# A change to a kernel

A Trainium2 kernel in raw Bass. Each change is traced through the code before it is run; then its result is given, and at the end why.

## The inputs

From the reference program:

~~~python
kernel_name = 'mk_conv_preact_d4_conv_nhwc128_e787d1'
~~~

The reference program's inputs, by name, type and shape:

~~~text
x: float32 [2, 128, 128, 128]
L0_conv_Wq: float32 [128, 128]
L0_conv_bq: float32 [128]
L0_conv_Wk: float32 [128, 128]
L0_conv_bk: float32 [128]
L0_conv_Wv: float32 [128, 128]
L0_conv_bv: float32 [128]
L0_conv_Wp: float32 [128, 128]
L0_conv_bp: float32 [128]
L0_conv_bias_table: float32 [2209, 4]
L1_conv_w1: float32 [128, 128, 16, 2]
L1_conv_w2: float32 [128, 128, 16, 2]
L1_conv_ff_w0: float32 [128, 512]
L1_conv_ff_b0: float32 [512]
L1_conv_ff_w1: float32 [512, 128]
L1_conv_ff_b1: float32 [128]
L1_conv_ln_g: float32 [128]
L1_conv_ln_b: float32 [128]
L2_conv_Wf: float32 [128, 128]
L2_conv_bf: float32 [128]
L2_conv_Wi: float32 [128, 128]
L2_conv_bi: float32 [128]
L2_conv_Wd: float32 [128, 128]
L2_conv_bd: float32 [128]
L2_conv_A_real: float32 [64, 7, 7]
L2_conv_A_imag: float32 [64, 7, 7]
L2_conv_B_real: float32 [64, 7, 7]
L2_conv_B_imag: float32 [64, 7, 7]
L3_conv_W_in: float32 [512, 128]
L3_conv_conv_w: float32 [256, 1, 3, 3]
L3_conv_conv_b: float32 [256]
L3_conv_x_proj_w: float32 [4, 40, 256]
L3_conv_dt_proj_w: float32 [4, 256, 8]
L3_conv_dt_proj_b: float32 [4, 256]
L3_conv_A_logs: float32 [1024, 16]
L3_conv_Ds: float32 [1024]
L3_conv_ln_w: float32 [256]
L3_conv_ln_b: float32 [256]
L3_conv_W_out: float32 [128, 256]
~~~

## The kernel

This version passes the check below. Parts that the changes do not touch are left out, as marked.

~~~python
from contextlib import ExitStack
import numpy as np
import concourse.bass as bass
from concourse import mybir
F32 = mybir.dt.float32
FR = mybir.dt.float32r
BF16 = mybir.dt.bfloat16
ALU = mybir.AluOpType
ACT = mybir.ActivationFunctionType
B, HW, C = 2, 128, 128
L = HW * HW
EPS = 1e-5
class Eng:
    def __init__(self, eng):
        self.eng, self.past = eng, {}
    def wait_ge(self, sem, n):
        if n > self.past.get(sem.name, 0):
            self.eng.wait_ge(sem, n)
            self.past[sem.name] = n
# ... lines 20 to 25 left out
    def sems(self, n):
        return [self.sem() for _ in range(n)]
    def buf(self, name, *shape, dt=F32, parts=128):
        n = int(np.prod(shape))
        t = self.ctx.enter_context(self.nc.sbuf_tensor(f"{self.name}_{name}", [parts, n], dt))
        a = t[:, :]
        if len(shape) == 2:
            a = a.rearrange("p (a b) -> p a b", a=shape[0])
        elif len(shape) == 3:
            a = a.rearrange("p (a b c) -> p a b c", a=shape[0], b=shape[1])
        elif len(shape) == 4:
            a = a.rearrange("p (a b c d) -> p a b c d", a=shape[0], b=shape[1], c=shape[2])
        return a
    def bufs(self, k, name, *shape, dt=F32, parts=128):
        return [self.buf(f"{name}{i}", *shape, dt=dt, parts=parts) for i in range(k)]
# ... lines 41 to 44 left out
        def _(e):
            e.sem_clear(range(nums[0], nums[-1] + 1))
# ... lines 47 to 79 left out
        nc.vector.scalar_tensor_tensor(out=d["nb"], in0=sm[:, 0:2], scalar=-1.0, in1=d["rs"],
                                       op0=ALU.mult, op1=ALU.mult).then_inc(s, 1)
def first_stats(nc, pool, ps, d, I):
    with ExitStack() as ctx:
        ph = Phase(nc, pool, ctx, "st")
# ... lines 85 to 90 left out
            def _(e):
                sp = Eng(e)
                for n in range(8):
                    sp.wait_ge(done, n - 3)
                    e.dma_start(x[n % 4], I["x"][:, n // 4, (n % 4) * 4096:(n % 4 + 1) * 4096]).then_inc(xs[n % 4], 16)
                    if n == 3:
                        for c in ("grp", "ident", "avg"):
                            e.dma_start(d[c], I[c]).then_inc(consts, 16)
            @block.vector
            def _(e):
                v = Eng(e)
                for n in range(8):
                    v.wait_ge(xs[n % 4], 16 * (n // 4 + 1))
                    b, q = n // 4, n % 4
                    for j in range(8):
                        at = (q * 8 + j) * 6
                        t = nc.vector.bn_stats(d["stats"][:, b, at:at + 6], x[q][:, j * 512:(j + 1) * 512])
                    t.then_inc(done, 1)
                v.wait_ge(done, 8)
                norm.aggregate(v, d["stats"])
                norm.on_dve(v)
            @block.tensor
            def _(e):
                pe = Eng(e)
                pe.wait_ge(consts, 48)
                norm.on_pe(pe)
            @block.scalar
            def _(e):
                norm.on_act(Eng(e))
    clear(nc, pool)
NO = 8
def l0_order():
    order = []
# ... lines 124 to 170 left out
    order = l0_order()
    sl_no, sl_end, ends = {}, [], {"a": 0, "v": 0}
    for kind, x in order:
        if kind in ("k", "v", "q", "s0", "s1"):
# ... lines 175 to 183 left out
        ph = Phase(nc, pool, ctx, "l0")
        w3, wp, rel, bv4 = ph.buf("w3", 3, 128), ph.buf("wp", 128), ph.buf("rel", 2, 4, 1024), ph.buf("bv4", 6)
        raw = ph.bufs(NO, "raw", 8, 72)
# ... lines 187 to 193 left out
        slot = [ps[:, 2 * i:2 * i + 2, :] for i in range(2)]
        PTp, Ob = [ps[:, 4 + i, :] for i in range(2)], [ps[:, 6 + i, :] for i in range(2)]
        w_ld, rel_ld, w_ok, b_mm, b_ok = ph.sems(5)
        x_ld, out_st = ph.sems(NO), ph.sems(2)
        x_nrm, sl_mm, sl_act, sl_dve, nm_done, e_done, pt_mm, pt_a, pt_d = ph.sems(9)
# ... lines 199 to 202 left out
            def _(e):
                sp = Eng(e)
                for j, n in enumerate("qkv"):
                    e.dma_start(w3[:, j, :], I["w" + n]).then_inc(w_ld, 16)
                e.dma_start(wp, I["wp"]).then_inc(w_ld, 16)
                e.dma_start(bv4[:, 0:4], I["b0"]).then_inc(w_ld, 16)
                for kind, x in order:
                    if kind == "load":
                        b, hf, o = x // 36, x // 18 % 2, x % 18
                        r0 = 1 if o == 0 else 119 if o == 17 else 8 * o - 8
                        if x >= NO:
                            sp.wait_ge(x_nrm, x - NO + 1)
                            sp.wait_ge(res, 4 * last_row(x - NO) + 4)
                        src = xin[:, b, :].rearrange("p (r c) -> p r c", c=128)
                        e.dma_start(raw[x % NO], src[:, r0:r0 + 8, 56 * hf:56 * hf + 72]).then_inc(x_ld[x % NO], 16)
                        if x == 3:
                            e.dma_start(rel, I["rel"].rearrange("p (a b c) -> p a b c", a=2, b=4)).then_inc(rel_ld, 16)
                    elif kind == "res" and x % 4 == 3:
                        row = x // 4
                        b, hf, wi = row // 16, row // 8 % 2, row % 8
                        sp.wait_ge(res, x + 1)
                        dst = xout[:, b, :].rearrange("p (r c) -> p r c", c=128)
                        e.dma_start(dst[:, wi * 16:wi * 16 + 16, 64 * hf:64 * hf + 64],
                                    outb[row % 2]).then_inc(out_st[row % 2], 16)
                for i in range(2):
                    sp.wait_ge(out_st[i], 16 * 16)
# ... lines 229 to 247 left out
                            t = nc.gpsimd.tensor_scalar(dst, sr, d["rs"][:, b:b + 1], d["nb"][:, b:b + 1], ALU.mult, ALU.add)
# ... lines 249 to 316 left out
                                t = nc.tensor.transpose(PTp[g4][:, g * 128:(g + 1) * 128], Pb[x % 4][:, c:c + 128], d["ident"])
# ... lines 318 to 442 left out
    order, mp_no = [], {}
# ... lines 444 to 450 left out
def layer1(nc, pool, ps, d, I, xin, xout):
    steps, mp_no = l1_steps()
    mp = lambda f, N: 64 * (N // 32) + mp_no[f, N % 32] + 1
    with ExitStack() as ctx:
        ph = Phase(nc, pool, ctx, "l1")
# ... lines 456 to 466 left out
        bank = [ps[:, i, :] for i in range(8)]
        c_ld, w_ld, ff_ld = ph.sems(3)
        x_ld, xr_ld, out_st = ph.sems(4), ph.sems(4), ph.sems(3)
        xa, xv, xt_mm, x_cp, d_mm, f_ev, g_mm, ga, gd, gp_mm, gt_cp, i_mm, i_ev = ph.sems(13)
        h1_mm, h1a, h1v, h2_mm, h2_ev, mp_mm, mp_fr, sq_done, sd_done, y_dv, add, st = ph.sems(12)
        norm = Norm(nc, ph, d, ps)
        with nc.Block() as block:
# ... lines 474 to 506 left out
            def _(e):
                pl = Eng(e)
                for N in range(64):
                    pl.wait_ge(y_dv, 3 * N + 3)
                    pl.wait_ge(xr_ld[N % 4], 16 * (N // 4 + 1))
                    pl.wait_ge(st, N - 2)
                    pl.wait_ge(out_st[N % 3], 16 * (N // 3))
                    nc.gpsimd.tensor_tensor(outr[N % 3], yr[N % 2], xr[N % 4], ALU.add).then_inc(add, 1)
            @block.tensor
            def _(e):
# ... lines 517 to 538 left out
                for b in range(B):
                    for dr in range(2):
                        idx = 2 * b + dr
                        for g in range(32):
                            G = 32 * idx + g
                            need = 4 * b + (4 if dr else g // 8 + 1)
# ... lines 545 to 610 left out
            def _(e):
                act = Eng(e)
                for b in range(B):
                    for q in range(4):
                        act.wait_ge(x_ld[q], 16 * (b + 1))
                        part = xf[:, q * 4096:q * 4096 + 2048]
                        nc.scalar.activation(part, part, ACT.Identity, bias=d["nb"][:, b:b + 1],
                                             scale=d["rs"][:, b:b + 1]).then_inc(xa, 1)
# ... lines 619 to 637 left out
                    for f, n in steps:
                        N = 32 * b + n
                        if f == "f1":
                            for m in range(3):
                                act.wait_ge(h1_mm, 4 * N + m + 1)
                                act.wait_ge(h2_mm, N - 1)
                                nc.scalar.activation(h1r[N % 2][:, m, :], bank[(4 * n + m) % 3], ACT.Relu,
                                                     bias=sm[:, m:m + 1]).then_inc(h1a, 1)
                        elif f == "f2":
# ... lines 647 to 649 left out
                            nc.scalar.activation(h2r[N % 2], bank[3 + n % 2], ACT.Identity,
                                                 bias=sm[:, 4:5]).then_inc(h2_ev, 1)
# ... lines 652 to 667 left out
                        nc.vector.tensor_scalar(part, part, d["rs"][:, b:b + 1], d["nb"][:, b:b + 1], ALU.mult,
                                                ALU.add).then_inc(xv, 1)
# ... lines 670 to 733 left out
def layer2(nc, pool, ps, d, I, xin, xout):
    N = 512
    NC = L // N
    at = lambda names, n, name: len(names) * n + names.index(name) + 1
    A_, E_, P_, V_ = ((lambda n, name, t=t: at(t, n, name)) for t in (L2_ACT, L2_PE, L2_POOL, L2_DVE))
    with ExitStack() as ctx:
        ph = Phase(nc, pool, ctx, "l2")
# ... lines 741 to 749 left out
        bank = [ps[:, i, :] for i in range(8)]
        c_ld, k_cp, pk_mm, pk_cp, act_s, pe_s, dve_s, pool_s, mv_a, mv_mm = ph.sems(10)
        bas_ld, xc_ld, xp_ld, res_ld, out_st = (ph.sems(2) for _ in range(5))
# ... lines 753 to 756 left out
        with nc.Block() as block:
            @block.sync
            def _(e):
                sp = Eng(e)
                def load(n):
                    s, i, sl = sets[n % 2], n % 2, slice(n * N, (n + 1) * N)
                    if n >= 2:
                        sp.wait_ge(dve_s, V_(n - 2, "st1"))
                        sp.wait_ge(pool_s, P_(n - 2, "o"))
                        sp.wait_ge(act_s, A_(n - 2, "xp1"))
                        sp.wait_ge(pe_s, E_(n - 2, "e1"))
                    e.dma_start(s["bas"], I["basis"][:, sl]).then_inc(bas_ld[i], 16)
                    e.dma_start(s["xc"], xin[:, :, sl]).then_inc(xc_ld[i], 16)
                    for o, x in halves(s["xp"], xin, n):
                        e.dma_start(o, x).then_inc(xp_ld[i], 16)
                    for o, x in halves(s["res"], xin, n):
                        e.dma_start(o, x).then_inc(res_ld[i], 16)
                e.dma_start(WG.rearrange("p a b -> p (a b)"), I["wg"]).then_inc(c_ld, 16)
                e.dma_start(bg, I["bg"]).then_inc(c_ld, 16)
                e.dma_start(kern.rearrange("p a b -> p (a b)"), I["kern"]).then_inc(c_ld, 16)
                load(0)
                for n in range(NC):
                    if n + 1 < NC:
                        load(n + 1)
                    sp.wait_ge(pool_s, P_(n, "o"))
                    for o, x in halves(outs[n % 2], xout, n):
                        e.dma_start(x, o).then_inc(out_st[n % 2], 16)
                for i in range(2):
                    sp.wait_ge(out_st[i], 64 * NC // 2)
            @block.tensor
            def _(e):
                pe = Eng(e)
                pe.wait_ge(c_ld, 48)
# ... lines 790 to 797 left out
                for n in range(NC):
                    s, i = sets[n % 2], n % 2
                    pe.wait_ge(bas_ld[i], 16 * (n // 2 + 1))
                    for j, w in enumerate((kern[:, 0, :], nk[:, 0, :], kern[:, 1, :], nk[:, 1, :])):
# ... lines 802 to 804 left out
                        nc.tensor.matmul(bank[j], w, s["bas"], start=True, stop=True).then_inc(pe_s, 1)
# ... lines 806 to 827 left out
            def _(e):
                act = Eng(e)
                for n in range(NC):
# ... lines 831 to 835 left out
                    for b in range(B):
                        nc.scalar.activation(s["xc"][:, b, :], s["xc"][:, b, :], ACT.Identity, bias=d["nb"][:, b:b + 1],
                                             scale=d["rs"][:, b:b + 1]).then_inc(act_s, 1)
                    for j, nm in enumerate(("Ar", "Ai")):
                        act.wait_ge(pe_s, E_(n, nm))
                        nc.scalar.activation(s["q2"][:, j, :], bank[j], ACT.Square).then_inc(act_s, 1)
# ... lines 842 to 844 left out
                    for k, gn in enumerate(("f0", "f1", "g0", "g1")):
                        act.wait_ge(pe_s, E_(n, gn))
                        nc.scalar.activation(s[gn[0]][:, k % 2, :], bank[4 + (6 * n + k) % 4], ACT.Sigmoid,
                                             bias=bg[:, k:k + 1]).then_inc(act_s, 1)
                    for h in range(2):
                        act.wait_ge(pe_s, E_(n, ("e0", "e1")[h]))
                        nc.scalar.activation(s["e"][:, h, :], bank[4 + (6 * n + 4 + h) % 4], ACT.Abs,
                                             bias=bg[:, 4 + h:5 + h]).then_inc(act_s, 1)
# ... lines 853 to 855 left out
                    nc.scalar.activation(s["e"], s["e"], ACT.Exp, scale=-1.0).then_inc(act_s, 1)
                    act.wait_ge(act_s, A_(n, "ex"))
                    nc.scalar.activation(s["e"], s["e"], ACT.Ln, bias=1.0).then_inc(act_s, 1)
                    act.wait_ge(xp_ld[i], 64 * (n // 2 + 1))
                    act.wait_ge(pk_cp, 1)
                    for h in range(2):
                        nc.scalar.activation(s["xp"][:, h, :], s["xp"][:, h, :], ACT.Identity, bias=pk[:, 2 * h + 1:2 * h + 2],
                                             scale=pk[:, 2 * h:2 * h + 1]).then_inc(act_s, 1)
                norm.on_act(act)
            @block.gpsimd
            def _(e):
# ... lines 867 to 871 left out
                for n in range(NC):
# ... lines 873 to 899 left out
                    pl.wait_ge(dve_s, V_(n, "r1"))
# ... lines 901 to 905 left out
            def _(e):
# ... lines 907 to 921 left out
                v.wait_ge(c_ld, 48)
                nc.vector.tensor_copy(nk[0:64, :, :], kern[0:64, 2:4, :])
                nc.vector.tensor_scalar(nk[64:128, :, :], kern[64:128, 2:4, :], -1.0, None, ALU.mult).then_inc(k_cp, 1)
                v.wait_ge(pk_mm, 1)
                nc.vector.tensor_copy(pk, bank[0][:, 0:4]).then_inc(pk_cp, 1)
                nc.vector.tensor_scalar(bg[:, 0:2], bg[:, 0:2], 2.0, None, ALU.add).then_inc(k_cp, 1)
                M, A, S = ALU.mult, ALU.add, ALU.subtract
                for n in range(NC):
# ... lines 930 to 941 left out
                    nc.vector.reciprocal(s["u2"], s["u1"]).then_inc(dve_s, 1)
# ... lines 943 to 974 left out
                    tt(s["m2"], s["m2"], A, s["u2"])
                    tt(s["u3"], s["u1"], M, s["tau"])
                    tt(s["a2"], s["u4"], M, s["u4"])
                    tt(s["a2"], s["a2"], A, s["u4"])
                    ts(s["u2"], s["u5"], -1.0, 1.0, M, A)
                    tt(s["a2"], s["a2"], A, s["u2"])
                    tt(s["b2"], s["u4"], M, s["u5"])
                    tt(s["b2"], s["u2"], S, s["b2"])
                    tt(s["u1"], s["a2"], M, s["u3"])
                    tt(s["u2"], s["a2"], M, s["m2"])
                    tt(s["u2"], s["b2"], S, s["u2"])
                    tt(s["u3"], s["a1"], M, s["u1"])
                    tt(s["u4"], s["u3"], M, s["tau"])
                    tt(s["u5"], s["a1"], M, s["u2"])
                    tt(s["m2"], s["b1"], M, s["u1"])
                    tt(s["u4"], s["u4"], A, s["u5"])
                    tt(s["u4"], s["u4"], A, s["m2"])
                    tt(s["b2"], s["b1"], M, s["u2"])
                    tt(s["u3"], s["u3"], M, s["del"])
                    tt(s["b2"], s["b2"], S, s["u3"])
                    v.wait_ge(pool_s, P_(n, "Mv"))
                    tt(s["w2"], s["w2"], M, s["u4"].unsqueeze(1).broadcast_to([128, 2, N]))
                    v.wait_ge(pool_s, P_(n, "o"))
                    for h in range(2):
                        mine()
                        nc.vector.bn_stats(d["stats"][:, h, n * 6:n * 6 + 6], outs[i][:, h, :]).then_inc(dve_s, 1)
                v.wait_ge(dve_s, V_(NC - 1, "st1"))
                for h in range(2):
                    nc.vector.bn_aggr(mvp[:, h, :], d["stats"][:, h, :]).then_inc(mv_a, 1)
                v.wait_ge(mv_mm, 1)
                for b in range(B):
# ... lines 1006 to 1121 stand in the diff
CHUNKS = [(b, kk, c, n == 0) for b in range(B) for kk in range(4)
          for n, c in enumerate(range(NCH) if kk < 2 else range(NCH - 1, -1, -1))]
NU = 32 * len(CHUNKS)
AHEAD = 9
def on_vector(it, g):
    m = it % 32
    return m in (15, 16) or g == 1 and m % 2 == 1 and m not in (5, 9, 13)
def scan_order():
    prep = {6: "x0", 7: "x1", 9: "ct", 11: "d0", 12: "d1", 13: "d2", 14: "d3", 17: "sp"}
    NC = len(CHUNKS)
    turn = {20: "t0", 21: "t1"}
    order = [("fetch", 0)]
    for k in prep.values():
        order += [(k, 0), (k + "_", 0)]
        if k == "x1":
# ... lines 1137 to 1139 left out
    for s in range(NU + 24):
        n, m = divmod(s, 32)
# ... lines 1142 to 1157 left out
        for at, kind in turn.items():
# ... lines 1159 to 1171 left out
        for at, kind in ((11, "yd0"), (13, "yd1")):
# ... lines 1173 to 1177 left out
        for at, kind in ((17, "yl"), (20, "t0_"), (21, "t1_"), (23, "yst")):
# ... lines 1179 to 1189 left out
def scan(nc, pool, ps, d, I):
    U, Y, BD = d["U"], d["Y"], d["BD"]
    order = scan_order()
# ... lines 1193 to 1195 left out
    for kind, x in order:
        if kind in ("x0", "x1", "ct", "d0", "d1", "d2", "d3", "t0", "t1"):
# ... lines 1198 to 1221 left out
        b, kk, c, _ = CHUNKS[j // 2]
        t = c * TL + part(j) * SL
        return Y[kk % 2, b, t:t + SL, :].rearrange("(j p) d -> p j d", p=128)
    with ExitStack() as ctx:
        ph = Phase(nc, pool, ctx, "sc")
# ... lines 1227 to 1237 left out
        a_exp, a_ok, b_st, sp_done, du_done, e0_done, fo_done = ph.sems(7)
        par_ld, u_ld, y_ld, y_st = ph.sems(2), ph.sems(2), ph.sems(2), ph.sems(2)
        b_ld = ph.sems(NBB)
        ex_done, db_done, sc_done, st_done, fw_mm, ev_a, ev_v, bk_mm = ph.sems(8)
        xb_mm, xb_act, xb_dve, ye_a, ye_v = ph.sems(5)
        with nc.Block() as block:
            @block.sync
            def _(e):
                sp = Eng(e)
                for kind, x in order:
                    if kind == "fetch":
                        b, kk, c, first = CHUNKS[x]
                        if first:
                            q = pno(x)
                            xp, dtw, pc, A, dg = par[q % 2]
# ... lines 1253 to 1269 left out
                    elif kind == "bb":
                        sp.wait_ge(b_st, 32 * (x // 16 + 1))
                        sp.wait_ge(db_done, x - NBB + 1)
                        src = BD[x // 8].rearrange("n t -> (n t)")[x % 8 * 2 * SL:(x % 8 + 1) * 2 * SL]
                        e.dma_start(Bb[x % NBB].rearrange("p a b -> p (a b)"),
                                    src.partition_broadcast(128)).then_inc(b_ld[x % NBB], 16)
# ... lines 1276 to 1287 left out
            def _(e):
                pe = Eng(e)
                def take(kind, x):
                    no = xb_no[kind, x]
# ... lines 1292 to 1360 left out
            def _(e):
                act = Eng(e)
                def exp(x, h):
# ... lines 1364 to 1369 left out
                    nc.scalar.activation(dA[q % 3], de[n % 2][:, h, s0 * SL:(s0 + 1) * SL], ACT.Exp,
                                         scale=par[pno(n) % 2][3][:, h, m:m + 1]).then_inc(ex_done, 1)
                for kind, x in order:
                    if kind == "fetch":
                        if CHUNKS[x][3]:
                            q = pno(x)
                            xp, dtw, pc, A, dg = par[q % 2]
# ... lines 1377 to 1386 left out
                    elif kind in ("x0_", "x1_"):
# ... lines 1388 to 1390 left out
                        nc.scalar.copy(X[:, q * SL:(q + 1) * SL], xb[0:48, :]).then_inc(xb_act, 1)
# ... lines 1392 to 1402 left out
                    elif kind == "sp_":
# ... lines 1404 to 1407 left out
                        for h in range(2):
                            nc.scalar.activation(de[x % 2][:, h, :], tmp[:, h, :], ACT.Softplus,
                                                 bias=par[pno(x) % 2][2][:, h, 16:17]).then_inc(sp_done, 1)
                    elif kind == "e0":
                        act.wait_ge(sp_done, 2 * x + 2)
                        act.wait_ge(a_ok, pno(x) + 1)
                        for j in (2 * x, 2 * x + 1):
                            act.wait_ge(st_done, 8 * (j - 4))
                            at = part(j) * SL + first_col(j)
                            for h in range(2):
                                t = nc.scalar.activation(E0[j % 4][:, h, :], par[pno(x) % 2][3][:, h, :], ACT.Exp,
                                                         scale=de[x % 2][:, h, at:at + 1])
# ... lines 1420 to 1447 left out
            def _(e):
                pl = Eng(e)
                for kind, x in order:
# ... lines 1451 to 1455 left out
                    elif kind == "dbu":
                        j, m = x // 8, 2 * (x % 8)
                        n = j // 2
                        if x >= 3:
                            jj, mm = (x - 3) // 8, 2 * ((x - 3) % 8)
# ... lines 1461 to 1465 left out
                            nc.gpsimd.tensor_tensor(state[:, mm:mm + 2, :], hr[(x - 3) % 3][:, :, :, end],
                                                    E0[ne % 4].rearrange("p h m -> p m h")[:, mm:mm + 2, :],
                                                    ALU.mult).then_inc(st_done, 1)
# ... lines 1469 to 1471 left out
                        nc.gpsimd.tensor_tensor(dBu[x % 3],
                                                du[n % 2][:, :, s0 * SL:(s0 + 1) * SL].unsqueeze(1).broadcast_to([128, 2, 2, SL]),
                                                Bb[x % NBB].unsqueeze(2).broadcast_to([128, 2, 2, SL]),
                                                ALU.mult).then_inc(db_done, 1)
                        if not starts(j):
                            pl.wait_ge(st_done, x - 7)
                            pl.wait_ge(db_done, x + 1)
                            at = dBu[x % 3][:, :, :, first_col(j)]
                            nc.gpsimd.tensor_tensor(at, at, state[:, m:m + 2, :], ALU.add).then_inc(fo_done, 1)
            @block.vector
            def _(e):
                v = Eng(e)
                for kind, x in order:
# ... lines 1485 to 1489 left out
                    elif kind == "scan":
# ... lines 1491 to 1497 left out
                        for h in range(2):
                            v.wait_ge(ex_done, 2 * x + h + 1)
                            nc.vector.tensor_tensor_scan(
                                hr[P % 3][:, x % 2, h, ::step], dA[(2 * x + h) % 3][:, ::step],
                                dBu[P % 3][:, x % 2, h, ::step], 0.0, ALU.mult, ALU.add).then_inc(sc_done, 1)
                    elif kind == "evv":
                        j, m = divmod(x, 16)
                        for g in range(2):
                            if on_vector(x, g):
# ... lines 1507 to 1509 left out
                                at = 4 * part(j) + 2 * g
                                c = CT[j // 2 % 2][:, at:at + 2, 8 + m:9 + m].broadcast_to([128, 2, 256])
                                nc.vector.tensor_tensor(hs[x % 3][:, 2 * g:2 * g + 2, :], hT[g], c,
                                                        ALU.mult).then_inc(ev_v, 1)
# ... lines 1514 to 1518 left out
                    elif kind in ("t0_", "t1_") and kk_of(x) >= 2:
# ... lines 1520 to 1523 left out
                        nc.vector.tensor_tensor(yt, xb, yt, ALU.add).then_inc(xb_dve, 1)
    clear(nc, pool)
def gate(nc, pool, ps, d, I, xin, xout):
    Y, N, NU = d["Y"], 512, 64
    order = [(k, s - lag) for s in range(NU + 4) for lag, k in ((4, "g4"), (3, "g3"), (2, "g2"), (1, "g1"), (0, "g0"))
             if 0 <= s - lag < NU]
    with ExitStack() as ctx:
        ph = Phase(nc, pool, ctx, "gt")
# ... lines 1532 to 1536 left out
        c_ld, y_add, xn_s, zp_mm, z_ev, gs, sq, nrm, tp_mm, tp_ev, zg, op_mm, o_dv = ph.sems(13)
        x_ld, y_ld, y2_ld, out_st = ph.sems(6), ph.sems(5), ph.sems(4), ph.sems(3)
        with nc.Block() as block:
            @block.sync
            def _(e):
                sp = Eng(e)
                e.dma_start(wz, I["winz"]).then_inc(c_ld, 16)
                e.dma_start(wo.rearrange("p a b -> p (a b)"), I["wout"]).then_inc(c_ld, 16)
                e.dma_start(lnp.rearrange("p a b -> p (a b)"), I["lnp"]).then_inc(c_ld, 16)
                for kind, n in order:
                    b, r = n // 32, n % 32
                    if kind == "g0":
                        sp.wait_ge(o_dv, n - 5)
                        e.dma_start(xr[n % 6], xin[:, b, r * N:(r + 1) * N]).then_inc(x_ld[n % 6], 16)
                        sp.wait_ge(tp_mm, 2 * (n - 4))
                        e.dma_start(yr[n % 5], Y[0, b, r * N:(r + 1) * N, :].rearrange("(a p) d -> p a d", p=128)
                                    ).then_inc(y_ld[n % 5], 16)
                        sp.wait_ge(y_add, n - 3)
                        e.dma_start(y2r[n % 4], Y[1, b].rearrange("(w h) d -> w h d", h=128)[:, 4 * r:4 * r + 4, :]
                                    ).then_inc(y2_ld[n % 4], 16)
                    elif kind == "g4":
                        sp.wait_ge(o_dv, n + 1)
                        e.dma_start(xout[:, b, r * N:(r + 1) * N], outr[n % 3]).then_inc(out_st[n % 3], 16)
                for i in range(3):
                    sp.wait_ge(out_st[i], 16 * ((NU + 2 - i) // 3))
            @block.gpsimd
            def _(e):
                pl = Eng(e)
                for kind, n in order:
                    if kind == "g3":
                        pl.wait_ge(tp_ev, 2 * n + 2)
                        pl.wait_ge(z_ev, 2 * n + 2)
                        nc.gpsimd.tensor_tensor(zr[n % 5], zr[n % 5], gr[n % 3], ALU.mult).then_inc(zg, 1)
                    elif kind == "g1":
                        pl.wait_ge(y_ld[n % 5], 16 * (n // 5 + 1))
                        pl.wait_ge(y2_ld[n % 4], 16 * (n // 4 + 1))
                        nc.gpsimd.tensor_tensor(yr[n % 5], yr[n % 5], y2r[n % 4], ALU.add).then_inc(y_add, 1)
            @block.tensor
            def _(e):
                pe = Eng(e)
                pe.wait_ge(c_ld, 48)
                for kind, n in order:
                    if kind == "g4":
                        pe.wait_ge(zg, n + 1)
                        pe.wait_ge(o_dv, n - 1)
                        for h in range(2):
                            t = nc.tensor.matmul(op[n % 2], wo[:, h, :], zr[n % 5][:, h, :], start=(h == 0), stop=(h == 1))
                        t.then_inc(op_mm, 1)
                    elif kind == "g3":
                        pe.wait_ge(nrm, n + 1)
                        for h in range(2):
                            k = 2 * n + h
                            pe.wait_ge(tp_ev, k - 3)
                            for a in range(4):
                                t = nc.tensor.transpose(tp[k % 4][:, a * 128:(a + 1) * 128],
                                                        yr[n % 5][:, a, h * 128:(h + 1) * 128], d["ident"])
                            t.then_inc(tp_mm, 1)
                    elif kind == "g1":
                        pe.wait_ge(xn_s, n + 1)
                        for h in range(2):
                            k = 2 * n + h
                            pe.wait_ge(z_ev, k - 1)
                            nc.tensor.matmul(zp[k % 2], wz[:, h * 128:(h + 1) * 128], xnr[n % 2], start=True,
                                             stop=True).then_inc(zp_mm, 1)
            @block.scalar
            def _(e):
                act = Eng(e)
                act.wait_ge(c_ld, 48)
                for kind, n in order:
                    if kind == "g3":
                        act.wait_ge(zg, n - 2)
                        for h in range(2):
                            k = 2 * n + h
                            act.wait_ge(tp_mm, k + 1)
                            nc.scalar.activation(gr[n % 3][:, h, :], tp[k % 4], ACT.Identity, bias=lnp[:, h, 1:2],
                                                 scale=lnp[:, h, 0:1]).then_inc(tp_ev, 1)
                    elif kind == "g2":
                        act.wait_ge(gs, 4 * n + 3)
                        nc.scalar.activation(sdr[n % 3], sdr[n % 3], ACT.Sqrt).then_inc(sq, 1)
                    elif kind == "g1":
                        act.wait_ge(op_mm, n - 4)
                        for h in range(2):
                            k = 2 * n + h
                            act.wait_ge(zp_mm, k + 1)
                            nc.scalar.activation(zr[n % 5][:, h, :], zp[k % 2], ACT.Silu).then_inc(z_ev, 1)
            @block.vector
            def _(e):
                v = Eng(e)
                for kind, n in order:
                    if kind == "g4":
                        v.wait_ge(op_mm, n + 1)
                        v.wait_ge(out_st[n % 3], 16 * (n // 3))
                        nc.vector.tensor_tensor(outr[n % 3], xr[n % 6], op[n % 2], ALU.add).then_inc(o_dv, 1)
# ... lines 1630 to 1636 left out
                    elif kind == "g2":
# ... lines 1638 to 1648 left out
                        nc.vector.tensor_scalar(sd, mv[:, :, 1], EPS, None, ALU.add).then_inc(gs, 1)
                        v.wait_ge(sq, n + 1)
                        nc.vector.reciprocal(sd, sd).then_inc(gs, 1)
                    elif kind == "g1":
                        b = n // 32
                        v.wait_ge(x_ld[n % 6], 16 * (n // 6 + 1))
                        v.wait_ge(zp_mm, 2 * (n - 1))
                        nc.vector.tensor_scalar(xnr[n % 2], xr[n % 6], d["rs"][:, b:b + 1], d["nb"][:, b:b + 1],
                                                ALU.mult, ALU.add).then_inc(xn_s, 1)
    clear(nc, pool)
def program(nc, I, xin, scratch, out):
    with ExitStack() as ctx:
        d = {}
        mem = ctx.enter_context(nc.sbuf_tensor("base", [128, 800], F32))
        ps = ctx.enter_context(nc.psum_tensor("ps", [128, 8, 512], F32))
        at = 0
# ... lines 1665 to 1673 left out
        d["BD"] = nc.dram_tensor("BD", (2 * len(CHUNKS), 16, SL), F32).ap()
# ... lines 1675 to 1682 left out
def _rel_index():
    q = np.arange(256)
    o, cb, r, c = np.meshgrid(np.arange(4), np.arange(2), np.arange(8), np.arange(16), indexing="ij")
# ... lines 1686 to 1688 left out
def _lay(inputs):
    g = {n: np.asarray(a) for n, a in inputs.items()}
    f = np.float32
    I = {"x": np.ascontiguousarray(g["x"].transpose(3, 0, 1, 2).reshape(128, B, L))}
# ... lines 1693 to 1699 left out
    I["ident"] = np.eye(128, dtype=f)
    I["avg"] = np.full((128, 128), 1 / 128, f)
    I["wf"] = np.ascontiguousarray(np.stack([g[f"L1_conv_w{n}"].transpose(0, 2, 3, 1) for n in (1, 2)])
                                   .reshape(2, 128, 4096))
# ... lines 1704 to 1706 left out
    I["dft"] = (np.stack([np.sin(th), np.cos(th), -np.sin(th)], 2).reshape(128, 48) * n_).astype(f)
    w = np.where(m == 0, 1.0, 2.0) * n_
    I["idft"] = np.stack([w * np.cos(th), -w * np.sin(th)], 2).reshape(128, 32).T.astype(f)
    I["ff0"] = g["L1_conv_ff_w0"]
    I["ff1"] = g["L1_conv_ff_w1"].reshape(4, 128, 128).transpose(1, 0, 2).reshape(128, 512)
    I["b1"] = np.concatenate([g["L1_conv_ff_b0"].reshape(4, 128).T] +
                             [g["L1_conv_" + n][:, None] for n in ("ff_b1", "ln_g", "ln_b")], 1)
    I["wg"] = np.concatenate([g[f"L2_conv_W{n}"] for n in "fid"], 1)
    bg = [g[f"L2_conv_b{n}"][64 * h:64 * h + 64] for n in "fid" for h in range(2)]
    I["bg"] = np.stack([np.concatenate([v, v]) for v in bg], 1)
    kern = np.zeros((128, 4, 2, 64), f)
    for i, n in enumerate("AB"):
        re, im = (g[f"L2_conv_{n}_{p}"].reshape(64, 49).T[:, None, :] for p in ("real", "imag"))
        kern[0:49, i], kern[64:113, i] = re, im
        kern[0:49, 2 + i], kern[64:113, 2 + i] = im, re
    I["kern"] = kern.reshape(128, 512)
    p, q = np.arange(49) // 7, np.arange(49) % 7
    u = np.arange(128)
    ph = (u[None, :, None] * (60 + p)[:, None, None] + u[None, None, :] * (60 + q)[:, None, None]) % 128
    ph = (2 * np.pi * ph / 128).reshape(49, L)
    basis = np.zeros((128, L), f)
    basis[0:49], basis[64:113] = np.cos(ph), np.sin(ph)
# ... lines 1729 to 1735 stand in the diff
    pw = g["L3_conv_x_proj_w"].transpose(0, 2, 1)
    xp[:, :, 0:8], xp[:, :, 8:24], xp[:, :, 32:48] = pw[:, :, 0:8], pw[:, :, 24:40], pw[:, :, 8:24]
    I["xproj"] = xp.reshape(4, 2, 128, 48).transpose(0, 2, 1, 3).reshape(4, 128, 96)
    I["dtw"] = g["L3_conv_dt_proj_w"].transpose(0, 2, 1)
    par = np.concatenate([g["L3_conv_A_logs"].reshape(4, 256, 16), g["L3_conv_dt_proj_b"].reshape(4, 256, 1),
                          g["L3_conv_Ds"].reshape(4, 256, 1)], 2)
    I["par"] = par.reshape(4, 2, 128, 18).transpose(0, 2, 1, 3).reshape(4, 128, 36)
    I["lnp"] = np.stack([half(g["L3_conv_ln_w"]), half(g["L3_conv_ln_b"])], 2).transpose(1, 0, 2).reshape(128, 4)
    I["wout"] = g["L3_conv_W_out"].T.reshape(2, 128, 128).transpose(1, 0, 2).reshape(128, 256)
    return I
def _build(nc, arrays):
    I = {n[3:]: nc.dram_tensor(n, a.shape, mybir.dt.from_np(a.dtype), kind="ExternalInput").ap()
         for n, a in arrays.items()}
    out = nc.dram_tensor("out_dram", (128, B, L), F32, kind="ExternalOutput").ap()
    scratch = [nc.dram_tensor(f"scr{i}", (128, B, L), F32).ap() for i in range(2)]
    program(nc, I, I["x"], scratch, out)
def kernel(**inputs):
    import concourse.bacc as _bacc
    from concourse.bass_utils import run_bass_kernel_spmd as _run
    arrays = {f"in_{n}": np.ascontiguousarray(a) for n, a in _lay(inputs).items()}
# ... lines 1756 to 1758 left out
    return np.ascontiguousarray(r.results[0]["out_dram"].reshape(128, B, HW, HW).transpose(1, 2, 3, 0))
~~~

## The check

Each version is built for the chip and then run in the instruction-level simulator with its race detector on. The run must end, and the outputs must be finite and agree with the reference within bounds. A version can fail by a data race, a semaphore race, a deadlock, NaN or inf, wrong values, a read of memory that it has not written, or a refusal by the build. The simulator fills memory that was never written with NaN and refuses most reads of bytes that still belong to an earlier tile.

## Change 1, to the kernel above

~~~diff
--- before.py
+++ after.py
@@ -1006,116 +1006,177 @@
                     nc.vector.tensor_copy(d["mv"][:, b, :], bank[4][:, 2 * b:2 * b + 2]).then_inc(norm.dve, 1)
                 norm.on_dve(v)
     clear(nc, pool)
+PE_TAPS, DVE_TAPS = (0, 4, 8), (1, 2, 3, 5, 6, 7)
+def conv_order():
+    order = []
+    rows = lambda n: 33 if n % 4 in (0, 3) else 34
+    tasks = lambda n: [("in", n, h, q) for q in range((rows(n) + 3) // 4) for h in range(2)]
+    order += tasks(0)
+    for u in range(33):
+        if u < 32:
+            order += [("tap", u // 4, h, 2 * u + h) for h in range(2)]
+            if u < 28:
+                t = tasks(u // 4 + 1)
+                order += t[u % 4 * 5:u % 4 * 5 + 5]
+        if u:
+            order += [("silu", (u - 1) // 4, h, 2 * u - 2 + h) for h in range(2)]
+    return order
 def conv(nc, pool, ps, d, I, xin):
     U = d["U"]
+    order = conv_order()
+    in_no = {}
+    for kind, *x in order:
+        if kind == "in":
+            in_no[tuple(x)] = len(in_no)
+    rows = lambda g: (max(32 * g - 1, 0), min(32 * g + 33, 128))
+    off = lambda n: 1 if n % 4 == 0 else 0
+    num = lambda n: 33 if n % 4 in (0, 3) else 34
+    wiped = {3: 1, 4: 2, 7: 3}
+    NT = len(PE_TAPS)
     with ExitStack() as ctx:
         ph = Phase(nc, pool, ctx, "cv")
-        win, cwb, cb = ph.buf("win", 256), ph.buf("cwb", 9, 256), ph.buf("cb", 2)
-        strips, raws = ph.bufs(2, "strip", 34, 130), ph.bufs(2, "raw", 34, 128)
+        win, wb, cb, cw = ph.buf("win", 256), ph.buf("wb", 2, 256), ph.buf("cb", 2), ph.buf("cw", 2, 9)
+        dg, pb = ph.buf("dg", NT, 2, 128), ph.buf("pb", 2, 2)
+        raws = ph.bufs(2, "raw", 34, 128)
+        xc = [ph.bufs(2, f"xc{i}", 34, 130) for i in range(2)]
+        acc = ph.bufs(4, "acc", 8, 128)
         u1, u2 = ph.bufs(2, "u1", 4, 32, 32), ph.bufs(2, "u2", 4, 32, 32)
-        c_ld, cw_done, zero, x_nrm, mm, ev, cpv, cpp = ph.sems(8)
+        slot = [ps[:, 2 * i:2 * i + 2, :] for i in range(3)]
+        bank = [ps[:, 6 + i, :] for i in range(2)]
+        c_ld, w_ok, b_mm, b_ok, zero, in_mm, xc_ev, tp_mm, dv, su = ph.sems(10)
         x_ld, u1_st, u2_st = ph.sems(2), ph.sems(2), ph.sems(2)
-        order = [(b, g) for b in range(B) for g in range(4)]
-        rows = lambda g: (max(32 * g - 1, 0), min(32 * g + 33, 128))
-        zeros = lambda n: 2 + sum(1 for q in range(2, n + 1) if q % 4 in (0, 3))
+        last_in = lambda n: max(v for key, v in in_no.items() if key[0] == n)
         with nc.Block() as block:
             @block.sync
             def _(e):
                 sp = Eng(e)
                 def load(n):
-                    b, g = order[n]
+                    b, g = divmod(n, 4)
                     r0, r1 = rows(g)
-                    o = r0 - (32 * g - 1)
-                    sp.wait_ge(x_nrm, n - 1)
-                    e.dma_start(raws[n % 2][:, o:o + r1 - r0, :].rearrange("p a b -> p (a b)"),
+                    if n >= 2:
+                        sp.wait_ge(in_mm, last_in(n - 2) + 1)
+                    e.dma_start(raws[n % 2][:, 0:r1 - r0, :].rearrange("p a b -> p (a b)"),
                                 xin[:, b, r0 * 128:r1 * 128]).then_inc(x_ld[n % 2], 16)
                 e.dma_start(win, I["winx"]).then_inc(c_ld, 16)
                 e.dma_start(cb, I["convb"]).then_inc(c_ld, 16)
-                e.dma_start(cwb.rearrange("p a b -> p (a b)"), I["convw"].partition_broadcast(128)).then_inc(c_ld, 16)
+                e.dma_start(cw.rearrange("p a b -> p (a b)"), I["convwt"]).then_inc(c_ld, 16)
                 load(0)
-                for n, (b, g) in enumerate(order):
-                    if n + 1 < len(order):
+                for n in range(8):
+                    b, g = divmod(n, 4)
+                    if n + 1 < 8:
                         load(n + 1)
                     for h in range(2):
-                        m = 2 * n + h
-                        sp.wait_ge(ev, 8 * m + 8)
+                        sp.wait_ge(su, 2 * (8 * n + 6 + h) + 2)
                         e.dma_start(U[0, b, h, :, g * 4096:(g + 1) * 4096],
-                                    u1[m % 2].rearrange("p a r c -> p (a r c)")).then_inc(u1_st[m % 2], 16)
-                        sp.wait_ge(cpv, m + 1)
-                        sp.wait_ge(cpp, m + 1)
+                                    u1[h].rearrange("p a r c -> p (a r c)")).then_inc(u1_st[h], 16)
                         e.dma_start(U[1, b, h].rearrange("p (a q l) -> p a q l", a=4, q=4)[:, :, g, :],
-                                    u2[m % 2].rearrange("p a r c -> p a (r c)")).then_inc(u2_st[m % 2], 16)
+                                    u2[h].rearrange("p a r c -> p a (r c)")).then_inc(u2_st[h], 16)
                 for i in range(2):
                     sp.wait_ge(u1_st[i], 128)
                     sp.wait_ge(u2_st[i], 128)
             @block.tensor
             def _(e):
                 pe = Eng(e)
-                pe.wait_ge(cw_done, 9)
-                for n in range(8):
-                    pe.wait_ge(x_nrm, n + 1)
+                pe.wait_ge(c_ld, 48)
+                for h in range(2):
+                    t = nc.tensor.matmul(bank[0][:, 2 * h:2 * h + 2], win[:, h * 128:(h + 1) * 128], d["nb"],
+                                         start=True, stop=True)
+                t.then_inc(b_mm, 1)
+                pe.wait_ge(w_ok, 1)
+                pe.wait_ge(b_ok, 1)
+                for kind, n, h, x in order:
+                    if kind == "in":
+                        no = in_no[n, h, x]
+                        r0, r1 = 4 * x, min(4 * x + 4, num(n))
+                        pe.wait_ge(x_ld[n % 2], 16 * (n // 2 + 1))
+                        pe.wait_ge(xc_ev, no - 1)
+                        nc.tensor.matmul(bank[no % 2][:, 0:128 * (r1 - r0)], wb[:, n // 4, h * 128:(h + 1) * 128],
+                                         raws[n % 2][:, r0:r1, :].rearrange("p a b -> p (a b)"),
+                                         start=True, stop=True).then_inc(in_mm, 1)
+                    elif kind == "tap":
+                        r = 8 * (x // 2 % 4)
+                        need = min(r + 9 - off(n), num(n) - 1) // 4
+                        pe.wait_ge(xc_ev, in_no[n, h, need] + 1)
+                        pe.wait_ge(zero, 1 + sum(1 for q in wiped if q <= n))
+                        if x >= 3:
+                            u, hh = divmod(x - 3, 2)
+                            pe.wait_ge(dv, 12 * u + hh + 1)
+                        for j in range(2):
+                            for i, tap in enumerate(PE_TAPS):
+                                at, dx = r + 4 * j + tap // 3, tap % 3
+                                t = nc.tensor.matmul(slot[x % 3][:, j, :].rearrange("p (r c) -> p r c", r=4), dg[:, i, h, :],
+                                                     xc[n % 2][h][:, at:at + 4, dx:dx + 128],
+                                                     start=(i == 0), stop=(i == NT - 1))
+                        t.then_inc(tp_mm, 1)
+            @block.scalar
+            def _(e):
+                act = Eng(e)
+                act.wait_ge(b_mm, 1)
+                nc.scalar.copy(pb.rearrange("p a b -> p (a b)"), bank[0][:, 0:4]).then_inc(b_ok, 1)
+                act.wait_ge(b_ok, 1)
+                for kind, n, h, x in order:
+                    if kind == "in":
+                        no = in_no[n, h, x]
+                        r0, r1 = 4 * x, min(4 * x + 4, num(n))
+                        act.wait_ge(in_mm, no + 1)
+                        if n >= 2:
+                            act.wait_ge(tp_mm, 8 * (n - 1))
+                            act.wait_ge(dv, 48 * (n - 1))
+                        nc.scalar.activation(xc[n % 2][h][:, off(n) + r0:off(n) + r1, 1:129],
+                                             bank[no % 2][:, 0:128 * (r1 - r0)].rearrange("p (a b) -> p a b", b=128),
+                                             ACT.Identity, bias=pb[:, h, n // 4:n // 4 + 1]).then_inc(xc_ev, 1)
+                    elif kind == "silu":
+                        u = x // 2
+                        r = 8 * (u % 4)
+                        act.wait_ge(dv, 12 * u + 10 + h + 1)
+                        act.wait_ge(u1_st[h], 16 * n)
+                        act.wait_ge(u2_st[h], 16 * n)
+                        src = acc[x % 4].rearrange("p r (a c) -> p a r c", a=4)
+                        nc.scalar.activation(u1[h][:, :, r:r + 8, :], src, ACT.Silu, bias=cb[:, h:h + 1]).then_inc(su, 1)
+                        nc.scalar.activation(u2[h][:, :, :, r:r + 8].rearrange("p a c r -> p a r c"), src, ACT.Silu,
+                                             bias=cb[:, h:h + 1]).then_inc(su, 1)
+            @block.gpsimd
+            def _(e):
+                pl = Eng(e)
+                for i in range(2):
                     for h in range(2):
-                        for r4 in range(8):
-                            k = 16 * n + 8 * h + r4
-                            pe.wait_ge(ev, k - 7)
-                            for tap in range(9):
-                                dy, dx = tap // 3, tap % 3
-                                t = nc.tensor.matmul(ps[:, k % 8, :].rearrange("p (r c) -> p r c", r=4),
-                                                     cwb[:, tap, h * 128:(h + 1) * 128],
-                                                     strips[n % 2][:, 4 * r4 + dy:4 * r4 + dy + 4, dx:dx + 128],
-                                                     start=(tap == 0), stop=(tap == 8))
-                            t.then_inc(mm, 1)
-            @block.scalar
-            def _(e):
-                act = Eng(e)
-                for n, (b, g) in enumerate(order):
-                    r0, r1 = rows(g)
-                    o, nr = r0 - (32 * g - 1), r1 - r0
-                    act.wait_ge(x_ld[n % 2], 16 * (n // 2 + 1))
-                    act.wait_ge(mm, 16 * (n - 1))
-                    act.wait_ge(zero, zeros(n))
-                    nc.scalar.activation(strips[n % 2][:, o:o + nr, 1:129], raws[n % 2][:, o:o + nr, :], ACT.Identity,
-                                         bias=d["nb"][:, b:b + 1], scale=d["rs"][:, b:b + 1]).then_inc(x_nrm, 1)
+                        nc.gpsimd.memset(xc[i][h][:, :, 0:1], 0.0)
+                        t = nc.gpsimd.memset(xc[i][h][:, :, 129:130], 0.0)
+                        if i == 0:
+                            t = nc.gpsimd.memset(xc[i][h][:, 0, 1:129], 0.0)
+                t.then_inc(zero, 1)
+                for n in wiped:
+                    pl.wait_ge(tp_mm, 8 * (n - 1))
+                    pl.wait_ge(dv, 48 * (n - 1))
                     for h in range(2):
-                        m = 2 * n + h
-                        act.wait_ge(cpv, m - 1)
-                        act.wait_ge(cpp, m - 1)
-                        act.wait_ge(u1_st[m % 2], 16 * (m // 2))
-                        act.wait_ge(c_ld, 48)
-                        for r4 in range(8):
-                            k = 8 * m + r4
-                            act.wait_ge(mm, k + 1)
-                            nc.scalar.activation(u1[m % 2][:, :, 4 * r4:4 * r4 + 4, :],
-                                                 ps[:, k % 8, :].rearrange("p (r a c) -> p a r c", r=4, a=4), ACT.Silu,
-                                                 bias=cb[:, h:h + 1]).then_inc(ev, 1)
-            @block.gpsimd
-            def _(e):
-                pl = Eng(e)
-                for m in range(16):
-                    pl.wait_ge(ev, 8 * m + 8)
-                    pl.wait_ge(u2_st[m % 2], 16 * (m // 2))
-                    for a in (0, 2):
-                        t = nc.gpsimd.tensor_copy(u2[m % 2][:, a, :, :], u1[m % 2][:, a, :, :].rearrange("p r c -> p c r"))
-                    t.then_inc(cpp, 1)
+                        t = nc.gpsimd.memset(xc[n % 2][h][:, 0 if n % 4 == 0 else 33, 1:129], 0.0)
+                    t.then_inc(zero, 1)
             @block.vector
             def _(e):
                 v = Eng(e)
                 v.wait_ge(c_ld, 48)
-                for tap in range(9):
-                    nc.vector.tensor_tensor(cwb[:, tap, :], cwb[:, tap, :], win, ALU.mult).then_inc(cw_done, 1)
-                for s in strips:
-                    nc.vector.memset(s, 0.0).then_inc(zero, 1)
-                for n, (b, g) in enumerate(order):
-                    if g in (0, 3) and n > 1:
-                        v.wait_ge(mm, 16 * (n - 1))
-                        nc.vector.memset(strips[n % 2][:, 0 if g == 0 else 33, :], 0.0).then_inc(zero, 1)
+                for i, tap in enumerate(PE_TAPS):
                     for h in range(2):
-                        m = 2 * n + h
-                        v.wait_ge(ev, 8 * m + 8)
-                        v.wait_ge(u2_st[m % 2], 16 * (m // 2))
-                        for a in (1, 3):
-                            t = nc.vector.tensor_copy(u2[m % 2][:, a, :, :], u1[m % 2][:, a, :, :].rearrange("p r c -> p c r"))
-                        t.then_inc(cpv, 1)
+                        nc.vector.tensor_scalar(dg[:, i, h, :], d["ident"], cw[:, h, tap:tap + 1], None, ALU.mult)
+                for b in range(2):
+                    t = nc.vector.tensor_scalar(wb[:, b, :], win, d["rs"][:, b:b + 1], None, ALU.mult)
+                t.then_inc(w_ok, 1)
+                for u in range(32):
+                    n, r = u // 4, 8 * (u % 4)
+                    v.wait_ge(zero, 1 + sum(1 for q in wiped if q <= n))
+                    for i, tap in enumerate(DVE_TAPS):
+                        for h in range(2):
+                            k = 2 * u + h
+                            if i:
+                                v.wait_ge(dv, 12 * u + 2 * (i - 1) + h + 1)
+                            else:
+                                v.wait_ge(tp_mm, k + 1)
+                                v.wait_ge(su, 2 * (k - 4) + 2)
+                            at, dx = r + tap // 3, tap % 3
+                            nc.vector.scalar_tensor_tensor(
+                                out=acc[k % 4], in0=xc[n % 2][h][:, at:at + 8, dx:dx + 128], scalar=cw[:, h, tap:tap + 1],
+                                in1=acc[k % 4] if i else slot[k % 3].rearrange("p j (r c) -> p (j r) c", c=128),
+                                op0=ALU.mult, op1=ALU.add).then_inc(dv, 1)
     clear(nc, pool)
 TL, SL = 1024, 512
 NCH = L // TL
@@ -1729,7 +1790,7 @@
     I["basis"] = basis
     win = g["L3_conv_W_in"].T
     I["winx"], I["winz"] = win[:, 0:256], win[:, 256:512]
-    I["convw"] = g["L3_conv_conv_w"].reshape(256, 9).T.reshape(2304)
+    I["convwt"] = g["L3_conv_conv_w"].reshape(2, 128, 9).transpose(1, 0, 2).reshape(128, 18)
     half = lambda v: v.reshape(2, 128, *v.shape[1:])
     I["convb"] = half(g["L3_conv_conv_b"]).T
     xp = np.zeros((4, 256, 48), f)
~~~

### Trace

1. The diff, hunk by hunk.
 - New `conv_order` lists "in", "tap" and "silu" entries; `in_no` numbers the "in" entries.
 - SBUF: `cwb` and `strips` go; `wb`, `cw`, `dg`, `pb`, `xc` (two sets × two halves, 34×130) and four `acc` come. `raws`, `u1`, `u2` stay.
 - PSUM: `slot` is banks 0-5 in three pairs, `bank` is banks 6 and 7.
 - Semaphores: `w_ok, b_mm, b_ok, in_mm, xc_ev, tp_mm, dv, su` are new names.
 - Sync: `load(n)` waits on `in_mm`; stores wait on `su`.
 - Tensor: bias matmul, in-projection, three diagonal taps.
 - Scalar: evacuates into `xc`, then two Silu writes.
 - GpSimd: border memsets. Vector: `dg`, `wb`, six taps in `acc`.
 - `_lay`: `convw` becomes `convwt`, [128, 18].

2. New names and space. `convwt` is built with 2×9 columns per partition and loaded into `cw` (2, 9), so sizes agree. Per partition, in bytes: `raws` 34,816, `xc` 70,720, `acc` 16,384, `u1` and `u2` 65,536, the small ones about 6,240, base 3,200. The total is about 196,900 against the roughly 208 KiB the Trainium skill gives as usable, so the printed buffers fit.

3. Setup. The bias matmuls write `bank[0][:, 2*h:2*h+2]` after `c_ld` 48. ACT copies after `b_mm` 1 and waits its own `b_ok` 1 before reading `pb`. PE holds at `pe.wait_ge(w_ok, 1)` and `pe.wait_ge(b_ok, 1)`, so `wb`, `dg` and bank 6 are settled before "in" 0. `w_ok` sits on the last DVE setup instruction, behind every `dg` write in a FIFO queue.

4. Does a row go unzeroed? n = 0 has `off` 1, fills rows 1..33, and row 0 of `xc[0]` comes from the `i == 0` memset. n = 3 fills rows 0..32 and needs row 33, written by n = 1; n = 4 needs row 0, written by n = 2; n = 7 needs row 33, written by n = 5. `wiped = {3: 1, 4: 2, 7: 3}` names exactly those, and taps wait for `1 + sum(...)`. The memset columns 0 and 129 are disjoint from ACT's `1:129`.

5. Does a tap read rows not yet evacuated? For n = 1, r = 24: `need` = min(33, 33)//4 = 8, the last piece. For n = 0, r = 0: need = min(8, 32)//4 = 2. DVE has no `xc_ev` wait, but its first tap waits `tp_mm` k+1, and that PE tap waited `xc_ev`. The furthest DVE row is r+9, the same as PE's. Covered.

6. PSUM reuse. Tap x waits `dv` ≥ 12u+hh+1 for (u, hh) = divmod(x−3, 2), the first DVE operation that read that slot. For x = 3 this is `dv` ≥ 1, matching x = 0. "in" number no waits `xc_ev` ≥ no−1, so piece no−2 is out of its bank. Both orders hold. `acc[k % 4]` is rewritten after `su` ≥ 2(k−4)+2, both Silu reads of k−4.

7. Order list by hand. `tasks(n)` has 9 pieces × 2 halves = 18 for every n. The start holds `tasks(0)`. Steps u = 0..3 add 5, 5, 5, 3 entries of `tasks(1)`. At u = 4, `t = tasks(u // 4 + 1)` is `tasks(2)`: the list there is tap x = 8, 9; five "in" entries with n = 2; then silu x = 2u−2+h = 6, 7. So silu 6 stands behind five "in" entries of n = 2 in the ACT stream.

8. Who supplies raw strip 2? PE's "in" with n = 2 does `pe.wait_ge(x_ld[n % 2], 16 * (n // 2 + 1))`, which is `x_ld[0]` ≥ 32. `load(0)` gives 16; only `load(2)` gives the next 16.

9. When is `load(2)` issued? SP runs `load(0)`, enters the loop with n = 0, issues `load(1)`, then for h = 0 meets `sp.wait_ge(su, 2 * (8 * n + 6 + h) + 2)`, which is `su` ≥ 14. `load(2)` belongs to iteration n = 1, after both waits of iteration 0 (14 and 16).

10. Can `su` reach 14 without `load(2)`? Each silu entry adds two. Silu x = 0..5 run in steps u = 1, 2, 3 and bring `su` to 12. Counts 13 and 14 come from silu x = 6, placed in step 4 after the five "in" entries. ACT's first such entry does `act.wait_ge(in_mm, no + 1)` with no = 36, so `in_mm` ≥ 37. PE has raised `in_mm` to 36 with n = 0 and n = 1, and its next in-matmul is the one waiting for `x_ld[0]` ≥ 32.

11. Could `Eng.wait_ge` drop a link? It skips a wait only if that engine already waited for as much or if the count is 0 or less. SP has not waited on `su`, PE had only 16 on `x_ld[0]`, and ACT only 36 on `in_mm`. All three waits are emitted. The cycle is SP (`su` 14) → ACT (`in_mm` 37) → PE (`x_ld[0]` 32) → SP's `load(2)`. Nothing timing-dependent enters it.

12. Remaining places. The second Silu writes `u2[h][:, :, :, r:r + 8].rearrange("p a c r -> p a c r")`, an identity: output dims are 4, 32, 8, while `src` is 4, 8, 32. Element counts agree, but the order does not: streamed element by element, this would transpose wrongly, and a builder that compares shapes would refuse it. The Trainium skill does not say which; no printed line settles it. Stores of `u1` and `u2` per h wait for both Silu counts, and rewriting waits on `u1_st[h]`, `u2_st[h]` ≥ 16n, so those are ordered.

13. Weighing. The three-way wait in steps 7-11 is certain on every schedule, at the start of the third strip, before any output exists. The wrong Silu layout would show only in values, which the stuck run never delivers; a shape refusal at build would come earlier but rests on unseen builder behaviour. The forecast is a deadlock, with a build refusal as the main alternative.

Verdict before the run: it deadlocks (chance of passing: 2 in 100).

### Result

The version deadlocked.

~~~text
DeadlockException: Deadlock detected!
simulate(): machine quiescent with 5 timeline(s) still parked — deadlock:
  Core 0: PE is stuck at I-56311 (EventSemaphore, just before kernel.py:1093): s10 (Sem110) is 16 and must be >= 32. PL I-239042 (TensorTensor, kernel.py:1630) would add 1, but comes 10470 instructions after I-57441, where PL is stuck; 194 more instructions would add to it.
  Core 0: ACT is stuck at I-57012 (EventSemaphore, just before kernel.py:1125): s5 (Sem105) is 36 and must be >= 37. PE I-56312 (Matmult, kernel.py:1093) would add 1, but comes 1 instruction after I-56311, where PE is stuck; 619 more instructions would add to it.
  Core 0: SP is stuck at I-56100 (DMACopy, kernel.py:1070): s9 (Sem109) is 12 and must be >= 14. ACT I-57022 (Activation, kernel.py:1135) would add 1, but comes 6 instructions after I-57012, where ACT is stuck; 371 more instructions would add to it.
  Core 0: PL is stuck at I-57441 (EventSemaphore, just before kernel.py:1152): s7 (Sem107) is 10 and must be >= 16. PE I-56327 (Matmult, kernel.py:1107) would add 1, but comes 11 instructions after I-56311, where PE is stuck; 129 more instructions would add to it.
  Core 0: DVE is stuck at I-57591 (EventSemaphore, just before kernel.py:1176): s7 (Sem107) is 10 and must be >= 11. PE I-56327 (Matmult, kernel.py:1107) would add 1, but comes 11 instructions after I-56311, where PE is stuck; 129 more instructions would add to it.
~~~

## Trying a fix

Steps 7 to 11 found it: SP's s9 (`su`) is 12 of 14, ACT's s5 (`in_mm`) 36 of 37, PE's s10 (`x_ld[0]`) 16 of 32. The load of strip n + 2 has to be issued before the stores of strip n.

~~~diff
--- before.py
+++ after.py
@@ -1062,8 +1062,9 @@
                 e.dma_start(cw.rearrange("p a b -> p (a b)"), I["convwt"]).then_inc(c_ld, 16)
                 load(0)
+                load(1)
                 for n in range(8):
                     b, g = divmod(n, 4)
-                    if n + 1 < 8:
-                        load(n + 1)
+                    if n + 2 < 8:
+                        load(n + 2)
                     for h in range(2):
                         sp.wait_ge(su, 2 * (8 * n + 6 + h) + 2)
~~~

`load(n + 2)` waits only for the in-matmuls of strip n. The Silu entries ahead of those need stores up to strip n-2, already issued, so the cycle is gone and `raws` stays protected by `in_mm`. No count or space grows. The remaining risk is a fault that the deadlock hid: wrong values from the transposed Silu write, should its axes be as step 12 says, or a race on `xc` or `acc`, whose printed waits appear sufficient. Chance of passing: 84 in 100.

The patched version passed the check.

The run confirms that the cycle is gone and that the outputs agree with the reference; the patched version was not run on a chip. The patch cures the fault: `load(n + 2)` waits for the in-matmuls of strip n, which that strip's stores need anyway, so no part of the change is lost. The forecast's doubt falls away: the line reads `"p a c r -> p a r c"`. The code shows no other place to mend.

## Why change 1 failed

The code decides it: a load may not wait for results queued behind its own consumer. In the old code a strip's results needed only strips up to itself, and `load(n + 1)` stood before the stores of strip n, so one strip of prefetch was enough. The same semaphore waits would hang a chip (not run); the Trainium skill lists unsatisfiable waits as a cause of hangs.

The trace in hindsight. The forecast was right, and steps 7 to 11 decided it. Step 12 is false about the second Silu, though not about the stores: it quotes `"p a c r -> p a c r"`, "an identity", where the code has `"p a c r -> p a r c"`. The output view is therefore 4, 8, 32, the shape of `src`, and writes the transposed layout. The patched version keeps that line, builds and agrees with the reference, so the doubt about a refusal or wrong values is settled for the check. Step 13 carries the same error in "The wrong Silu layout". The space total of 196,896 bytes, the wiped rows and the reuse counts in steps 2 to 6 recount correctly. The decision rested on no left-out line.

To carry over. When a change lets consumers run a strip ahead, place the prefetch by hand against the new order: list what each load waits behind on its queue, and check that none of it needs that load's data.
